# A change to a kernel

A Trainium2 kernel in raw Bass. Each change is traced through the code before it is run; then its result is given, and at the end why.

## The inputs

From the reference program:

~~~python
kernel_name = 'mk_prb_d1_jaxref_r8_713634'
_drawn_inputs = setup_inputs
def setup_inputs(seed: int=0):
    np.random.seed(seed)
    _w = jnp.asarray
    def _L0_attn_setup():
        import math
        import jax, jax.numpy as jnp
        import numpy as np
        D_MODEL = 128
        N_HEADS = 16
        HEAD_DIM = D_MODEL // N_HEADS
        def build_rope_cache(seq_len, head_dim):
            half = head_dim // 2
            inv_freq = 1.0 / 10000.0 ** (jnp.arange(half, dtype=jnp.float32) / half)
            pos = jnp.arange(seq_len, dtype=jnp.float32)
            angles = jnp.outer(pos, inv_freq)
            return (jnp.cos(angles)[None, None], jnp.sin(angles)[None, None])
        def apply_rope(x, cos, sin):
            half = x.shape[-1] // 2
            x1, x2 = (x[..., :half], x[..., half:])
            return jnp.concatenate((x1 * cos - x2 * sin, x1 * sin + x2 * cos), axis=-1)
        key = jax.random.key(seed)
        ks = jax.random.split(key, 5)
        B, S = (2, 256)
        bound = 1.0 / math.sqrt(D_MODEL)
        x = jax.random.normal(ks[0], (B, S, D_MODEL), dtype=jnp.float32)
        qkv_w = jax.random.uniform(ks[1], (3 * D_MODEL, D_MODEL), minval=-bound, maxval=bound, dtype=jnp.float32)
        qkv_b = jax.random.uniform(ks[2], (3 * D_MODEL,), minval=-bound, maxval=bound, dtype=jnp.float32)
        out_w = jax.random.uniform(ks[3], (D_MODEL, D_MODEL), minval=-bound, maxval=bound, dtype=jnp.float32)
        out_b = jax.random.uniform(ks[4], (D_MODEL,), minval=-bound, maxval=bound, dtype=jnp.float32)
        return {'x': x, 'qkv_w': qkv_w, 'qkv_b': qkv_b, 'out_w': out_w, 'out_b': out_b}
    _L0_attn_in = _L0_attn_setup()
    def _L0_ffn_setup():
        import jax, jax.numpy as jnp
        import numpy as np
        TOP_K = 2
        key = jax.random.key(seed)
        ks = jax.random.split(key, 6)
        B, S, D, F, E = (2, 256, 128, 512, 8)
        sd = 1.0 / np.sqrt(D)
        sf = 1.0 / np.sqrt(F)
        return {'x': jax.random.normal(ks[0], (B, S, D), jnp.float32), 'gate_w': jax.random.normal(ks[1], (D, E), jnp.float32) * sd, 'w1': jax.random.normal(ks[2], (E, D, F), jnp.float32) * sd, 'b1': jax.random.normal(ks[3], (E, F), jnp.float32) * 0.01, 'w2': jax.random.normal(ks[4], (E, F, D), jnp.float32) * sf, 'b2': jax.random.normal(ks[5], (E, D), jnp.float32) * 0.01}
    _L0_ffn_in = _L0_ffn_setup()
    _d = {'L0_attn_x': _L0_attn_in['x'], 'L0_attn_qkv_w': _L0_attn_in['qkv_w'], 'L0_attn_qkv_b': _L0_attn_in['qkv_b'], 'L0_attn_out_w': _L0_attn_in['out_w'], 'L0_attn_out_b': _L0_attn_in['out_b'], 'L0_ffn_gate_w': _L0_ffn_in['gate_w'], 'L0_ffn_w1': _L0_ffn_in['w1'], 'L0_ffn_b1': _L0_ffn_in['b1'], 'L0_ffn_w2': _L0_ffn_in['w2'], 'L0_ffn_b2': _L0_ffn_in['b2']}
    _x0 = _d['L0_attn_x']
    _d['L0_attn_x'] = jax.random.normal(jax.random.fold_in(jax.random.key(seed), 1), (8, 512, 128), dtype=_x0.dtype)
    del _x0
    return _d
def setup_inputs(seed=0):
    import zlib
    import numpy as np
    out = dict(_drawn_inputs(seed))
    spreads = {}
    factors = {'L0_ffn_b1': 8.0, 'L0_ffn_b2': 8.0}
    for name, (base, spread) in spreads.items():
        noise = np.random.default_rng([zlib.crc32(name.encode()), seed]).standard_normal(out[name].shape)
        drawn = base * np.exp(spread * noise) if base else spread * noise
        out[name] = jnp.asarray(drawn.astype(out[name].dtype))
    for name, factor in factors.items():
        out[name] = (out[name] * factor).astype(out[name].dtype)
    return out
~~~

## The kernel

This version passes the check below. Parts that the changes do not touch are left out, as marked.

~~~python
import math
from contextlib import ExitStack
import numpy as np
import concourse.bass as bass
from concourse import mybir
F32 = mybir.dt.float32
F32R = mybir.dt.float32r
U32, I32 = mybir.dt.uint32, mybir.dt.int32
BF16 = mybir.dt.bfloat16
ALU = mybir.AluOpType
ACT = mybir.ActivationFunctionType
AX = mybir.AxisListType
NB, S, D = 8, 512, 128
H, HD = 16, 8
HALF = HD // 2
P = 128
TJ = S // P
NT = NB * TJ
G = 4
NI = H // G
E, F = 8, 512
EPS = 1e-5
SCALE = 1.0 / math.sqrt(HD)
NEG = -1e38
# ... lines 25 to 29 left out
PW = sum(CHUNK_W)
BLOCKS = (2 * NB * S + E * (P - 1)) // P + 1
# ... lines 32 to 39 left out
PIECES = 5 * 16
# ... lines 41 to 50 left out
class Batch:
    def __init__(self, n, turn=None):
        self.n, self.turn = n, turn
    def at(self, count, each):
        return count if self.turn is None else self.turn * int(2 * each) + count
    def plus(self, k):
        return Batch(self.n + k, self.turn)
PAIRS = 6
# ... lines 59 to 70 left out
def ring_of(n):
    out = []
    for i in range(NI):
        for pair in range(PAIRS):
# ... lines 75 to 85 left out
def ring(key, b=None, where=None):
    if where == "pro":
        return RING_PRO.index(key)
# ... lines 89 to 96 stand in the diff
    START.append(START[-1] + len(slots_of(_n)))
FULL = len(slots_of(1))
assert all(len(slots_of(n)) == FULL for n in range(1, NB - 2))
def slot(key, b=None, where=None):
    if where == "pro":
        s = PRO.index(key)
# ... lines 103 to 108 left out
def block_kernel(nc, x, wqkv, qkb, vb, wo, ob, rope, gw, w1, w2, b2, route, out):
    ctx = ExitStack()
    with ctx:
        def sb(name, shape, dt=F32):
            return ctx.enter_context(nc.sbuf_tensor(name, shape, dt))
        def sem(name):
            return ctx.enter_context(nc.semaphore(name))
        acc = sb("acc", [P, NT, D])
# ... lines 117 to 119 left out
        ident = sb("ident", [P, P])
        xnT = sb("xnT", [P, NB * S])
        stacks = [sb(f"stack{p}", [P, 2, NI, S], F32R) for p in range(2)]
        stack_q, stack_k = ([t[:, w] for t in stacks] for w in range(2))
        v32 = [sb(f"v32_{p}", [P, TJ, H, 32]) for p in range(2)]
        probs = [sb(f"probs{p}", [P, G, PW]) for p in range(2)]
# ... lines 126 to 131 left out
        rope_sb = sb("rope_sb", [P, 2, S])
        w_sb = sb("w_sb", [P, 5 * D])
        wo_sb = sb("wo_sb", [P, D])
        gw_sb = sb("gw_sb", [P, E])
        qkb_sb = sb("qkb_sb", [P, 4])
        vb_sb = sb("vb_sb", [P, D])
        ob_sb = sb("ob_sb", [P, D])
# ... lines 139 to 148 left out
        zeros = sb("zeros", [32, S], F32R)
        rec = sb("rec", [P, TJ, G])
        identb = sb("identb", [P, P], BF16)
        maskb = sb("maskb", [P, 2, P], BF16)
# ... lines 153 to 155 left out
        def parts(room, *shapes):
            views, at = [], 0
            for shape in shapes:
                n = math.prod(shape)
                v = room[:, at:at + n]
                views.append(v if len(shape) == 1 else v.rearrange("p (a b) -> p a b", a=shape[0]) if len(shape) == 2
                             else v.rearrange("p (a b c) -> p a b c", a=shape[0], b=shape[1]))
                at += n
            return views
        h, w1_e, xgT, y = parts(scratch, (2, FC, P), (2, F + FC), (2, P), (TURN, D))
        h, w1_e, xgT, y = ([v[:, k] for k in range(v.shape[1])] for v in (h, w1_e, xgT, y))
        w2_e = [sb(f"w2_e{p}", [P, F + D]) for p in range(2)]
        xg = [sb(f"xg{p}", [P, D]) for p in range(TURN)]
        YB = 4
        yg = sb("yg", [P, YB, D])
        share = sb("share", [P, 2, NT])
# ... lines 172 to 180 stand in the diff
        st = ctx.enter_context(nc.psum_tensor("st", [P, ST_BANKS, 512], F32))
        wk = ctx.enter_context(nc.psum_tensor("wk", [P, SLOTS, 2, 512], F32))
        po = ctx.enter_context(nc.psum_tensor("po", [P, 512], F32))
        h_ps, y_ps, xT_ps = [st[:, k] for k in range(2)], [st[:, 2], po], [wk[:, k, 0] for k in range(2)]
        xg_dram = nc.dram_tensor("xg_dram", (BLOCKS * P, D), F32, kind="Internal").ap()
        y_dram = nc.dram_tensor("y_dram", (BLOCKS * P, D), F32, kind="Internal").ap()
        out_v = out.rearrange("b (j p) d -> p (b j) d", p=P)
        f_loaded = sem("f_loaded")
        f_blank = sem("f_blank")
# ... lines 190 to 195 left out
        f_placed = sem("f_placed")
# ... lines 197 to 209 left out
        f_sum = sem("f_sum")
        f_out = sem("f_out")
# ... lines 212 to 221 stand in the diff
        s_xn = sem("s_xn")
        s_chain = sem("s_chain")
        s_pc = sem("s_pc")
# ... lines 225 to 229 left out
        st_full = sem("st_full")
        st_free = sem("st_free")
# ... lines 232 to 237 left out
        stacked = [sem(f"stacked{i}") for i in range(NI)]
# ... lines 239 to 246 left out
        s_zero = sem("s_zero")
        s_red = sem("s_red")
# ... lines 249 to 256 left out
        s_rec = sem("s_rec")
        s_at = sem("s_at")
        x_v = x.rearrange("b (j p) d -> p b j d", p=P)
        out_v = out.rearrange("b (j p) d -> p (b j) d", p=P)
        m_dram = nc.dram_tensor("m_dram", (NI, 2, G * TJ, P), F32, kind="Internal").ap()
        N_CONST = 7 * 16
        def wait(eng, s, v):
            if not (isinstance(v, int) and v <= 0):
                eng.wait_ge(s, v)
        def qrow(t, i, r, n=HD):
            return t.rearrange("(g r) i t -> i r g t", g=G)[i, r:r + n]
        def loops(eng, step, experts):
            for n in range(NB):
                if n == EXPERTS_AT:
                    experts()
                step(Batch(n))
# ... lines 273 to 284 left out
        def blocks(eng, body, ahead):
            for n in range(TURN):
                body(Block(n), True)
            with eng.Fori(1, BLOCKS // TURN - 1) as turn:
                for n in range(TURN):
                    body(Block(n, turn), True)
            for n in range(BLOCKS - TURN, BLOCKS):
                body(Block(n), n + ahead < BLOCKS)
        def expert_of(eng, k):
            at = k.plus(0)
            return eng.value_load(expert[0:1, at:at + 1] if isinstance(at, int) else expert[0:1, bass.ds(at, 1)],
                                  min_val=0, max_val=E - 1)
        def experts_done(eng):
            eng.wait_ge(f_y, BLOCKS)
            for q in range(TURN):
                eng.wait_ge(f_ys[q], 16 * (BLOCKS // TURN))
        block = ctx.enter_context(nc.Block())
        @block.sync
        def _(sp):
            sp.dma_start(acc[:, 0:TJ, :], x_v[:, 0]).then_inc(s_x[0], 16)
            sp.dma_start(w_sb[:, :], wqkv).then_inc(s_c, 16)
            sp.dma_start(qkb_sb[:, :], qkb).then_inc(s_c, 16)
            sp.dma_start(rope_sb[:, :, :], rope).then_inc(s_c, 16)
            sp.dma_start(acc[:, TJ:2 * TJ, :], x_v[:, 1]).then_inc(s_x[1], 16)
            sp.dma_start(vb_sb[:, :], vb.partition_broadcast(P)).then_inc(s_c, 16)
            sp.dma_start(ob_sb[:, :], ob.partition_broadcast(P)).then_inc(s_c, 16)
            sp.dma_start(wo_sb[:, :], wo).then_inc(s_c, 16)
            sp.dma_start(gw_sb[:, :], gw).then_inc(s_c, 16)
            for b in range(2, NB):
                sp.dma_start(acc[:, TJ * b:TJ * b + TJ, :], x_v[:, b]).then_inc(s_x[b], 16)
            def load_xTb(b):
                p = b.n % 2
                wait(sp, s_xnT, b.at(b.n + 1, 1))
                wait(sp, v_ready, b.at(b.n - 1, 1))
                col = b.at(b.n * S, S)
                src = xnT[:, col:col + S] if isinstance(col, int) else xnT[:, bass.ds(col, S)]
                sp.dma_start(xTb[p][:, :], src).then_inc(xtb[p], 16)
            def stack(b, i):
                p = b.n % 2
                if b.n >= 2:
                    sp.wait_ge(st_full, ring(("T", i, PAIRS - 1, 1), b.plus(-2)) + 1)
                wait(sp, split, b.at(2 * b.n + 2, 2))
                wait(sp, stacked[i], b.at(PIECES * b.n, PIECES))
                src = slice(32 * i, 32 * i + 32)
                both = stacks[p][:, :, i, :]
                for dst, what in ((both[0:P:4, 0], halves[src, 2]), (both[0:P:4, 1], halves[src, 1]),
                                  (both[1:P:4], halves[src, 2:4]), (both[2:P:4], halves[src, 0:2]),
                                  (both[3:P:4, 0], zeros[:, :])):
                    sp.dma_start(dst.bitcast(F32), what.bitcast(F32)).then_inc(stacked[i], 16)
            def put_mrows(b, i):
                wait(sp, mrow_done, b.at(NI * b.n + i + 1, NI))
                sp.dma_start(m_dram[i].rearrange("r (g j) t -> (g j) r t", g=G),
                             mrow[i][:, :, :].bitcast(F32)).then_inc(mstored, 16)
                sp.wait_ge(mstored, b.at(16 * (NI * b.n + i + 1), 16 * NI))
                wait(sp, mrows[i], b.at(32 * b.n, 32))
                sp.wait_ge(stacked[i], b.at(PIECES * (b.n + 1), PIECES))
                for r in range(2):
                    sp.dma_start(stack_q[b.n % 2][3 + 4 * r:P:32, i, :].bitcast(F32),
                                 m_dram[i, r].rearrange("(g j) t -> g (j t)", g=G)).then_inc(mrows[i], 16)
            sp.dma_start(table[:, :], route).then_inc(f_route_in, 16)
            sp.wait_ge(s_zero, 1)
            sp.wait_ge(s_ones, 2)
            load_xTb(Batch(0))
# ... lines 348 to 361 stand in the diff
                    if i == 0:
                        put_mrows(b, NI - 1)
                    elif b.n + 1 < NB:
                        put_mrows(b.plus(1), i - 1)
                    if b.n + 2 < NB:
                        stack(b.plus(2), i)
                if b.n + 3 < NB:
                    load_xTb(b.plus(3))
            def experts():
                sp.wait_ge(f_scattered, 16 * 2 * NT)
# ... lines 372 to 374 left out
                store(Block(BLOCKS - 2))
                store(Block(BLOCKS - 1))
# ... lines 377 to 391 left out
            loops(sp, step, experts)
            sp.wait_ge(f_sum, 2 * NT)
            sp.wait_ge(acc_done, NB - 1)
            last = TJ * (NB - 1)
            sp.dma_start(out_v[:, 0:last, :], acc[:, 0:last, :]).then_inc(f_out, 16)
            sp.wait_ge(acc_done, NB)
            sp.dma_start(out_v[:, last:, :], acc[:, last:, :]).then_inc(f_out, 16)
# ... lines 399 to 422 stand in the diff
                pool.wait_ge(st_free, (ring(key, b.plus(-2)) if b.n > 1 else ring((*key, b.n), None, "pro")) + 1)
                wait(pool, split, b.at(2 * b.n, 2))
                a_, b_ = ev[:, 2 * k], ev[:, 2 * k + 1]
                nc.gpsimd.tensor_tensor(a_, a_, rope_sb[:, 0], ALU.mult).then_inc(s_rp, 1)
# ... lines 427 to 439 stand in the diff
                                             xn[:, t, :], None).then_inc(f_scattered, 16)
            def gather(n):
                t, c = divmod(n, 2)
                wait(pool, f_sum, n - YB + 1)
                nc.gpsimd.indirect_dma_start(yg[:, n % YB, :], None, y_dram[:, :],
                                             bass.IndirectOffsetOnAxis(place[:, c, t:t + 1], 0)).then_inc(f_yg[n % YB], 16)
            def step(b):
                for i in range(NI):
                    gpar = i % 2
                    period = NI * b.n + i
                    for u in range(PAIRS):
# ... lines 451 to 453 left out
                        if c < 2:
                            v = probs[gpar][:, 2 * gp:2 * gp + 2, at:at + P]
                            pat = [[0, 2], [1, P]]
                            nc.gpsimd.affine_select(out=v, in_=v, pattern=pat, compare_op=ALU.is_ge, fill=0.0,
                                                    base=0, channel_multiplier=-1).then_inc(masked, 1)
                        else:
                            for k in range(2):
                                v = probs[gpar][:, 2 * gp:2 * gp + 2, at + 256 * k:at + 256 * k + P]
                                last = nc.gpsimd.affine_select(out=v, in_=v, pattern=[[0, 2], [1, P]],
                                                               compare_op=ALU.is_ge, fill=0.0, base=0,
                                                               channel_multiplier=-1)
# ... lines 465 to 467 left out
                    if b.n < EXPERTS_AT:
                        if period == 0:
                            pool.wait_ge(f_placed, 1)
                            pool.wait_ge(f_blanked, 16 * (BLOCKS // CLEAR))
# ... lines 472 to 476 left out
            loops(pool, step, lambda: experts_done(pool))
        @block.scalar
        def _(act):
            def evac_qk(b, k, where=None):
                wait(act, roped, b.at(2 * (b.n - 1) + k + 1, 2))
                for h in range(2):
# ... lines 483 to 485 left out
                    nc.scalar.activation(ev[:, m], st[:, n % ST_BANKS, :], ACT.Identity, bias=qkb_sb[:, m:m + 1]).then_inc(st_free, 1)
            def evac_plain(key, b, where, dst, done, count):
                w, n = slot(key, b, where)
                act.wait_ge(wk_full[w], n)
                nc.scalar.activation(dst, wk[:, w, 0, :], ACT.Copy).then_inc(done, 1)
                act.wait_ge(done, count)
                act.sem_inc(wk_free[w], 1)
            act.wait_ge(s_c, N_CONST)
            for b in range(2):
                evac_plain(("XT", b), None, "pro", xnT[:, S * b:S * b + S], s_xnT, b + 1)
            for b in range(2):
                evac_qk(Batch(b), 0, "pro")
                evac_qk(Batch(b), 1, "pro")
            for b in range(2, NB):
                evac_plain(("XT", b), None, "pro", xnT[:, S * b:S * b + S], s_xnT, b + 1)
# ... lines 501 to 509 left out
            def exps(b, i, pair):
                gp, c = divmod(pair, 3)
                group = NI * b.n + i
                if pair == 0:
                    wait(act, pv_done, b.at(group - 1, NI))
                if pair == 0 and group == 1:
                    act.wait_ge(f_shares, 1)
                    act.wait_ge(f_blanked, 16 * (BLOCKS // CLEAR))
                at, w = CHUNK_AT[c], CHUNK_W[c]
                for h in range(2):
                    n = ring(("T", i, pair, h), b)
                    act.wait_ge(st_full, n + 1)
                    nc.scalar.activation(probs[i % 2][:, 2 * gp + h, at:at + w], st[:, n % ST_BANKS, 0:w],
                                         ACT.Exp, scale=SCALE).then_inc(st_free, 1)
            def step(b):
                most = b.n + 2 < NB
                for i in range(NI):
                    if b.n == EXPERTS_AT - 1 and i == 2:
                        act.wait_ge(f_scattered, 16 * 2 * NT)
# ... lines 529 to 535 left out
                    if b.n == EXPERTS_AT - 1 and i == 3:
                        nc.scalar.dma_start(w2_sb[:, :, 0:F], w2).then_inc(f_loaded, 16)
                        nc.scalar.dma_start(w2_sb[:, :, F:], b2.partition_broadcast(P)).then_inc(f_loaded, 16)
# ... lines 539 to 569 left out
            nc.scalar.activation(lead[:, :], lead[:, :], ACT.Exp).then_inc(f_exp, 1)
            loops(act, step, experts)
            evac_o(Batch(NB - 1), NI - 1)
            evac_at(Batch(NB - 1), None, "epi")
        @block.vector
        def _(dve):
            chain = [0]
            def link(ins):
                chain[0] += 1
                ins.then_inc(s_chain, 1)
                dve.wait_ge(s_chain, chain[0])
            for t in v32:
                nc.vector.memset(t[:, :, :, :], 0.0).then_inc(s_vz, 1)
# ... lines 583 to 607 stand in the diff
                    wait(dve, stacked[p], b.at(PIECES * b.n, PIECES))
                nc.vector.tensor_copy(high[k], qk[:, k]).then_inc(s_hi, 1)
                dve.wait_ge(s_hi, b.at(2 * b.n + k + 1, 2))
                nc.vector.tensor_tensor(low[k], qk[:, k], high[k].bitcast(F32), ALU.subtract).then_inc(split, 1)
            def put_v(b, key, key_b, where):
                bank, n = slot(key, key_b, where)
                dve.wait_ge(wk_full[bank], n)
                wait(dve, pv_done, b.at(NI * (b.n - 1), NI))
                src = wk[:, bank, 0, :].rearrange("p (j h d) -> p j h d", j=TJ, h=H)
                bias = vb_sb[:, :].rearrange("p (h d) -> p h d", h=H).unsqueeze(1).to_broadcast([P, TJ, H, HD])
                nc.vector.tensor_tensor(v32[b.n % 2][:, :, :, 0:HD], src, bias, ALU.add).then_inc(v_ready, 1)
                dve.wait_ge(v_ready, b.at(b.n + 1, 1))
                dve.sem_inc(wk_free[bank], 1)
            def maxima(b, key_b, i, pair, where=None, turns=False):
                gp, c = divmod(pair, 3)
                if pair == 0:
                    wait(dve, s_mt, b.at(NI * b.n + i - 1, NI))
                w, n = slot(("S", i, pair), key_b, where)
                dve.wait_ge(wk_full[w], n)
                g = slice(2 * gp, 2 * gp + 2)
                if c == 0:
                    dst, src = part[i % 2][:, g, :], wk[:, w, :, 0:3 * P].rearrange("p h (u k) -> p h u k", u=3)
                else:
                    dst, src = nm[i % 2][:, g, c + 1], wk[:, w, :, 0:(c + 2) * P]
                if turns:
                    nc.vector.tensor_reduce(dst, src, AX.X, ALU.max, negate=True).then_inc(s_red, 1)
                else:
                    nc.vector.tensor_reduce(dst, src, AX.X, ALU.max, negate=True).then_inc(wk_free[w], 1)
                if pair == 5:
                    dve.wait_ge(wk_free[w], n)
                    nc.vector.tensor_copy(nm[i % 2][:, :, 0], part[i % 2][:, :, 0]).then_inc(nm_done, 1)
                    nc.vector.tensor_tensor(nm[i % 2][:, :, 1], part[i % 2][:, :, 1], part[i % 2][:, :, 2],
                                            ALU.min).then_inc(nm_done, 1)
            def max_rows(b, key, key_b, i, where):
                w, n = slot(key, key_b, where)
                dve.wait_ge(wk_full[w], n)
                wait(dve, mrows[i], b.at(32 * b.n, 32))
                src = wk[0:G * TJ, w, 0, 3 * P:4 * P]
                nc.vector.tensor_copy(mrow[i][:, 0, :], src).then_inc(s_mh, 1)
                dve.wait_ge(s_mh, b.at(NI * b.n + i + 1, NI))
                nc.vector.tensor_tensor(mrow[i][:, 1, :], src, mrow[i][:, 0, :].bitcast(F32),
                                        ALU.subtract).then_inc(mrow_done, 1)
                dve.wait_ge(mrow_done, b.at(NI * b.n + i + 1, NI))
                dve.sem_inc(wk_free[w], 1)
            def norm(b, key, key_b, i, where=None):
# ... lines 653 to 660 left out
                nc.vector.tensor_tensor(dst, src[:, :, :, 0:HD], rec[:, :, :].unsqueeze(3).to_broadcast([P, TJ, G, HD]),
                                        ALU.mult).then_inc(attn_done, 1)
                dve.wait_ge(attn_done, b.at(NI * b.n + i + 1, NI))
                dve.sem_inc(wk_free[bank], 1)
            def add_out(b, key_b, where=None):
                bank, n = slot("OP", key_b, where)
                dve.wait_ge(wk_full[bank], n)
                wait(dve, f_sum, GATHERS * (NI * (b.n + 1 - EXPERTS_AT) + 2) if key_b else 2 * NT)
                row = b.at(TJ * b.n, TJ)
                t = acc[:, row:row + TJ, :] if isinstance(row, int) else acc[:, bass.ds(row, TJ), :]
                nc.vector.tensor_tensor(t, wk[:, bank, 0, :].rearrange("p (j d) -> p j d", j=TJ), t,
                                        ALU.add).then_inc(acc_done, 1)
# ... lines 673 to 682 stand in the diff
            nc.vector.tensor_copy(logits[:, :, :], wk[:, bank, 0, 0:NT * E].rearrange("p (t e) -> p t e", e=E)).then_inc(wk_free[bank], 1)
            dve.wait_ge(wk_free[bank], n)
            dve.wait_ge(s_xr, NB)
            links = [0]
            def link(ins):
                links[0] += 1
                ins.then_inc(f_route, 1)
                dve.wait_ge(f_route, links[0])
            def along_e(v):
                return v.unsqueeze(2).to_broadcast([P, NT, E])
            prefers = prefer.unsqueeze(1).to_broadcast([P, NT, E])
            dve.wait_ge(f_route_in, 16)
            scores = logits
            for c in range(2):
                link(nc.vector.tensor_reduce(best[:, c], scores[:, :, :], AX.X, ALU.max))
                link(nc.vector.tensor_tensor(tmp[:, :, :], scores[:, :, :], along_e(best[:, c]), ALU.is_equal))
                link(nc.vector.tensor_tensor(tmp[:, :, :], tmp[:, :, :], prefers, ALU.mult))
                link(nc.vector.tensor_reduce(share[:, c], tmp[:, :, :], AX.X, ALU.max))
                link(nc.vector.tensor_tensor(chosen[:, c], prefers, along_e(share[:, c]), ALU.is_equal))
                if c == 0:
                    link(nc.vector.scalar_tensor_tensor(lower[:, :, :], chosen[:, 0], -3e38, logits[:, :, :],
                                                        ALU.mult, ALU.add))
# ... lines 705 to 717 stand in the diff
                nc.vector.tensor_copy(sums[2 + k][:, :, :], wk[:, bank, 0, k * NT * E:(k + 1) * NT * E].rearrange(
# ... lines 719 to 732 stand in the diff
            b, step = 0, 1
            while step < E:
                nc.vector.tensor_copy(ends[1 - b][:, 0:step], ends[b][:, 0:step])
# ... lines 736 to 749 stand in the diff
            nc.vector.tensor_scalar(expert[:, :], expert_f[:, :], float(E - 1), None, ALU.min).then_inc(f_experts, 1)
            dve.wait_ge(f_exp, 1)
            link(nc.vector.tensor_scalar(share[:, 1], lead[:, :], 1.0, None, ALU.add))
            link(nc.vector.reciprocal(share[:, 0], share[:, 1]))
            nc.vector.tensor_tensor(share[:, 1], share[:, 0], lead[:, :], ALU.mult).then_inc(f_shares, 1)
# ... lines 755 to 761 left out
            def finish(k):
                dve.wait_ge(f_down, k.plus(1))
                wait(dve, f_ys[k.q], k.landed(-1))
                nc.vector.tensor_tensor(y[k.q][:, :], y_ps[k.p][:, 0:D], w2_e[k.p][:, F:], ALU.add).then_inc(f_y, 1)
# ... lines 766 to 781 left out
            def add_expert(n):
# ... lines 783 to 785 left out
                nc.vector.scalar_tensor_tensor(acc[:, t, :], yg[:, n % YB, :], share[:, c, t:t + 1], acc[:, t, :],
                                               ALU.mult, ALU.add).then_inc(f_sum, 1)
            def step(b):
                more, most = b.n + 1 < NB, b.n + 2 < NB
                for i in range(NI):
                    for pair in range(PAIRS):
                        if more:
                            maxima(b.plus(1), b, i, pair, None, pair == 1)
                        if pair == 1 and more:
                            dve.wait_ge(s_red, b.at(NI * b.n + i + NI, NI))
# ... lines 796 to 815 left out
        def _(pe):
            def fill(key, b, where=None):
# ... lines 818 to 820 left out
            def scores(b, key_b, i, pair, where=None, turns=None):
                gp, c = divmod(pair, 3)
                q, k = stack_q[b.n % 2], stack_k[b.n % 2]
                w = fill(("S", i, pair), key_b, where)
                if turns is not None:
                    of, ti = turns
                    pe.wait_ge(nm_done, of.at(2 * (NI * of.n + ti + 1), 2 * NI))
                    nc.tensor.matmul(wk[0:G * TJ, w, 0, 3 * P:4 * P], nm[ti % 2][:, :, :].rearrange("p g j -> p (g j)"),
                                     ident[:, :], start=True, stop=True, skip_group_check=True).then_inc(s_mt, 1)
                if b.n >= NB:
                    pe.wait_ge(s_mt, of.at(NI * of.n + ti + 1, NI))
                    pe.sem_inc(wk_full[w], 1)
                    return
                for at, j in ([(0, 0), (P, 1)] if c == 0 else [(0, c + 1)]):
                    for h in range(2):
                        g = 2 * gp + h
                        r, width = slice(32 * g, 32 * g + 32), (j + 1) * P
                        nc.tensor.matmul(wk[:, w, h, at:at + width], q[r, i, j * P:j * P + P], k[r, i, 0:width],
                                         start=at == 0, stop=False, skip_group_check=True)
                for h in range(2):
                    if c == 0:
                        diag, mask = wk[:, w, h, :].rearrange("p (a t) -> p a t", a=2)[:, :, 0:P], maskb[:, :, :]
                    else:
                        diag, mask = wk[:, w, h, (c + 1) * P:(c + 2) * P], maskb[:, 0, :]
                    last = nc.tensor.matmul(diag, identb[:, :], mask, start=False, stop=True, skip_group_check=True)
                last.then_inc(wk_full[w], 1)
# ... lines 847 to 909 left out
            def project_out(b, key_b, where=None):
                pe.wait_ge(st_free, ring("AT", key_b.plus(0) if key_b else None, where) + 1)
                bank = fill("OP", key_b, where)
                for j in range(TJ):
                    last = nc.tensor.matmul(wk[:, bank, 0, j * D:j * D + D], attnT[:, j * P:j * P + P], wo_sb[:, :],
# ... lines 915 to 918 left out
            def turn_x(b):
                pe.wait_ge(s_xn, TJ * (b + 1))
                bank = fill(("XT", b), None, "pro")
# ... lines 922 to 928 stand in the diff
            for b in (Batch(0), Batch(1)):
                for k in range(2):
# ... lines 931 to 956 stand in the diff
                for i in range(NI):
                    prev, weighs = (b if i else b.plus(-1)), i > 0 or b.n > 0
                    if more:
                        wait_stack(b1, i)
                    for pair in range(PAIRS):
                        scores_t(b, i, pair)
                        turned = (b if i == 0 else b1, (i - 1) % NI) if pair == 1 else None
                        if more or pair == 1 and i == 0:
                            scores(b1, b, i, pair, None, turned)
# ... lines 966 to 983 left out
            def turn_xg(k):
                pe.wait_ge(f_xg[k.q], k.landed())
                wait(pe, f_xTs, k.plus(-1))
                nc.tensor.transpose(xT_ps[k.p][:, 0:P], xg[k.q][:, :], ident[:, :]).then_inc(f_xT, 1)
# ... lines 988 to 1059 left out
~~~

## The check

Each version is built for the chip and then run in the instruction-level simulator with its race detector on. The run must end, and the outputs must be finite and agree with the reference within bounds. A version can fail by a data race, a semaphore race, a deadlock, NaN or inf, wrong values, a read of memory that it has not written, or a refusal by the build. The simulator fills memory that was never written with NaN and refuses most reads of bytes that still belong to an earlier tile. The race detector takes semaphore waits and drains, with what follows from them, as order. Queue order serves between TensorE's matmuls and transposes, except in the row-tile case below; on another engine it does not order a compute instruction's write after an earlier compute instruction's read, whatever the distance. It also counts as data races, when nothing orders them, two engines on one PSUM bank and 32-partition quadrant, reads included; two matmuls from different row tiles of one tiling mode into one bank and quadrant; and two Pool instructions in which different Q7 cores both read or both write the same 16 partitions, the cores being counted from each operand's start partition. A wait on an engine's compute instruction covers its earlier compute instructions. Most reads of SBUF or PSUM bytes last written under another tensor's name are refused, padding included.

## Change 1, to the kernel above

~~~diff
--- before.py
+++ after.py
@@ -89,8 +89,10 @@
     if where == "epi":
         return RING_START[NB]
     return b.at(RING_START[b.n] + ring_of(b.n).index(key), RING_FULL)
-PRO = [("XT", 0), ("XT", 1), ("V", 0)]
-PRO += [("XT", b) for b in range(2, NB)] + ["GT"] + [("S", i, p) for i in range(NI) for p in range(PAIRS)] + ["CT"]
+def _s(i):
+    return [("S", i, p) for p in range(PAIRS)]
+PRO = [("XT", 0), ("XT", 1), ("V", 0), ("XT", 2), ("XT", 3)] + _s(0) + [("XT", 4), ("XT", 5)] + _s(1)
+PRO += [("XT", 6), ("XT", 7), "GT"] + _s(2) + ["CT"] + _s(3)
 EPI = ["N", "OP"]
 START = [len(PRO)]
 for _n in range(NB):
@@ -172,9 +174,9 @@
         place = sb("place", [P, 2, NT], U32)
         expert = sb("expert", [P, BLOCKS], I32)
         blocks_i = sb("blocks_i", [P, E], I32)
-        chosen, lower, tmp, either, sums, beyond, blank, table, best, lead, ends, starts, expert_f, place_f = parts(
-            probs[1][:, :, :].rearrange("p g w -> p (g w)"), (2, NT, E), (NT, E), (NT, E), (NT, E), (4, NT, E), (BLOCKS, E),
-            (6, D), (E + BLOCKS + 2 * P,), (2, NT), (NT,), (2, E), (E,), (BLOCKS,), (2, NT))
+        chosen, picked, lower, tmp, either, sums, beyond, blank, table, best, lead, ends, starts, expert_f, totals = parts(
+            probs[1][:, :, :].rearrange("p g w -> p (g w)"), (2, NT, E), (2, NT, E), (NT, E), (NT, E), (NT, E), (4, NT, E), (BLOCKS, E),
+            (6, D), (E + BLOCKS + 2 * P,), (2, NT), (NT,), (2, E), (E,), (BLOCKS,), (E,))
         sums, ends = [sums[:, k] for k in range(4)], [ends[:, k] for k in range(2)]
         prefer, number = table[:, 0:E], table[:, E:E + BLOCKS]
         ones, above = table[:, E + BLOCKS:E + BLOCKS + P], table[:, E + BLOCKS + P:]
@@ -212,10 +214,12 @@
         f_route_in = sem("f_route_in")
         f_counts = sem("f_counts")
         f_shares = sem("f_shares")
+        f_starts = sem("f_starts")
+        f_rank = sem("f_rank")
+        s_ident = sem("s_ident")
         s_x = [sem(f"s_x{b}") for b in range(NB)]
         s_c = sem("s_c")
         s_ones = sem("s_ones")
-        s_consts = sem("s_consts")
         s_stat = sem("s_stat")
         s_eps = sem("s_eps")
         s_rstd = sem("s_rstd")
@@ -348,14 +352,15 @@
             load_xTb(Batch(1))
             for i in range(NI):
                 stack(Batch(0), i)
-            for i in range(NI):
-                stack(Batch(1), i)
-            load_xTb(Batch(2))
             sp.wait_ge(f_blank, 1)
             for k in range(0, BLOCKS, CLEAR):
                 sp.dma_start(xg_dram[k * P:(k + CLEAR) * P, :].rearrange("(k p) d -> p k d", p=P),
                              blank[:, :, :]).then_inc(f_blanked, 16)
-            for i in range(NI - 1):
+            put_mrows(Batch(0), 0)
+            for i in range(NI):
+                stack(Batch(1), i)
+            load_xTb(Batch(2))
+            for i in range(1, NI - 1):
                 put_mrows(Batch(0), i)
             def step(b):
                 for i in range(NI):
@@ -399,24 +404,29 @@
             sp.wait_ge(f_out, 32)
         @block.gpsimd
         def _(pool):
-            for t in stack_k:
-                nc.gpsimd.memset(t.bitcast(F32), 1.0).then_inc(s_ones, 1)
-            nc.gpsimd.memset(zeros[:, :].bitcast(F32), 0.0).then_inc(s_zero, 1)
             nc.gpsimd.memset(ident[:, :], 0.0).then_inc(s_pc, 1)
-            nc.gpsimd.memset(maskb[:, :, :], 0.0).then_inc(s_pc, 1)
             nc.gpsimd.memset(half[:, :], -0.5).then_inc(s_pc, 1)
-            nc.gpsimd.memset(blank[:, :, :], 0.0).then_inc(f_blank, 1)
-            pool.wait_ge(s_pc, 3)
+            pool.wait_ge(s_pc, 2)
             nc.gpsimd.affine_select(out=ident[:, :], in_=ident[:, :], pattern=[[-1, P]], compare_op=ALU.not_equal,
-                                    fill=1.0, base=0, channel_multiplier=1).then_inc(s_pc, 1)
-            nc.gpsimd.affine_select(out=maskb[:, :, :], in_=maskb[:, :, :], pattern=[[0, 2], [-1, P]],
-                                    compare_op=ALU.is_ge, fill=NEG, base=0, channel_multiplier=1).then_inc(s_pc, 1)
-            pool.wait_ge(s_pc, 5)
-            nc.gpsimd.tensor_copy(identb[:, :], ident[:, :]).then_inc(s_consts, 1)
-            for b in range(NB):
+                                    fill=1.0, base=0, channel_multiplier=1).then_inc(s_ident, 1)
+            def root(b):
                 pool.wait_ge(s_eps, b + 1)
                 nc.gpsimd.tensor_tensor(rstd[:, TJ * b:TJ * b + TJ], rstd[:, TJ * b:TJ * b + TJ], half[:, :],
                                         ALU.pow).then_inc(s_rstd, 1)
+            root(0)
+            nc.gpsimd.memset(maskb[:, :, :], 0.0).then_inc(s_pc, 1)
+            pool.wait_ge(s_pc, 3)
+            nc.gpsimd.affine_select(out=maskb[:, :, :], in_=maskb[:, :, :], pattern=[[0, 2], [-1, P]],
+                                    compare_op=ALU.is_ge, fill=NEG, base=0, channel_multiplier=1).then_inc(s_pc, 1)
+            pool.wait_ge(s_ident, 1)
+            nc.gpsimd.tensor_copy(identb[:, :], ident[:, :]).then_inc(s_pc, 1)
+            root(1)
+            nc.gpsimd.memset(blank[:, :, :], 0.0).then_inc(f_blank, 1)
+            nc.gpsimd.memset(zeros[:, :].bitcast(F32), 0.0).then_inc(s_zero, 1)
+            root(2)
+            for t in stack_k:
+                nc.gpsimd.memset(t.bitcast(F32), 1.0).then_inc(s_ones, 1)
+            root(3)
             pool.wait_ge(s_c, N_CONST)
             def rope_qk(b, k):
                 key = ("QK"[k], 1)
@@ -427,13 +437,42 @@
                 nc.gpsimd.tensor_tensor(b_, b_, rope_sb[:, 1], ALU.mult).then_inc(s_rp, 1)
                 pool.wait_ge(s_rp, b.at(4 * b.n + 2 * k + 2, 4))
                 nc.gpsimd.tensor_tensor(qk[:, k], a_, b_, ALU.add).then_inc(roped, 1)
-            for b in range(2):
-                rope_qk(Batch(b), 0)
-                rope_qk(Batch(b), 1)
+            rope_qk(Batch(0), 0)
+            root(4)
+            rope_qk(Batch(0), 1)
+            root(5)
+            root(6)
+            root(7)
+            rope_qk(Batch(1), 0)
+            rope_qk(Batch(1), 1)
             for b in range(NB):
                 pool.wait_ge(s_xn, TJ * (b + 1))
                 t = acc[:, TJ * b:TJ * b + TJ, :]
                 nc.gpsimd.tensor_tensor(t, t, ob_sb[:, :].unsqueeze(1).to_broadcast([P, TJ, D]), ALU.add).then_inc(s_xr, 1)
+            links = [0]
+            def link(ins):
+                links[0] += 1
+                ins.then_inc(f_rank, 1)
+                pool.wait_ge(f_rank, links[0])
+            pool.wait_ge(f_counts, 2)
+            a, step, upto = 0, 1, sums[2]
+            while step < NT:
+                nc.gpsimd.tensor_copy(sums[a][:, 0:step, :], upto[:, 0:step, :])
+                link(nc.gpsimd.tensor_tensor(sums[a][:, step:, :], upto[:, step:, :], upto[:, :NT - step, :], ALU.add))
+                upto, a, step = sums[a], 1 - a, 2 * step
+            rank = sums[a]
+            link(nc.gpsimd.tensor_tensor(rank[:, :, :], upto[:, :, :], sums[2][:, :, :], ALU.subtract))
+            link(nc.gpsimd.tensor_tensor(rank[:, :, :], rank[:, :, :], sums[3][:, :, :], ALU.add))
+            pool.wait_ge(f_starts, 1)
+            link(nc.gpsimd.tensor_tensor(rank[:, :, :], rank[:, :, :], starts[:, :].unsqueeze(1).to_broadcast([P, NT, E]), ALU.add))
+            for c in range(2):
+                link(nc.gpsimd.tensor_tensor(picked[:, c], rank[:, :, :], chosen[:, c], ALU.mult))
+            width = E
+            while width > 1:
+                width //= 2
+                link(nc.gpsimd.tensor_tensor(picked[:, :, :, 0:width], picked[:, :, :, 0:width],
+                                             picked[:, :, :, width:2 * width], ALU.add))
+            nc.gpsimd.tensor_copy(place[:, :, :], picked[:, :, :, 0]).then_inc(f_placed, 1)
             def scatter(n):
                 t, c = divmod(n, 2)
                 nc.gpsimd.indirect_dma_start(xg_dram[:, :], bass.IndirectOffsetOnAxis(place[:, c, t:t + 1], 0),
@@ -583,25 +622,21 @@
             dve.wait_ge(s_vz, 2)
             for t in v32:
                 nc.vector.memset(t[:, :, :, HD:HD + 1], 1.0).then_inc(s_vz, 1)
-            for b in range(NB):
+            def measure(b):
                 dve.wait_ge(s_x[b], 16)
-                for j in range(TJ):
-                    t = TJ * b + j
+                for t in range(TJ * b, TJ * b + TJ):
                     nc.vector.bn_stats(stats[:, t, :], acc[:, t, :]).then_inc(s_stat, 1)
                 dve.wait_ge(s_stat, TJ * (b + 1))
-                for j in range(TJ):
-                    t = TJ * b + j
+                for t in range(TJ * b, TJ * b + TJ):
                     nc.vector.bn_aggr(mv[:, t, :], stats[:, t, :]).then_inc(s_mv, 1)
                 dve.wait_ge(s_mv, TJ * (b + 1))
                 nc.vector.tensor_scalar_add(rstd[:, TJ * b:TJ * b + TJ], mv[:, TJ * b:TJ * b + TJ, 1],
                                             EPS).then_inc(s_eps, 1)
+            def normalise(b):
                 dve.wait_ge(s_rstd, b + 1)
-                for j in range(TJ):
-                    t = TJ * b + j
+                for t in range(TJ * b, TJ * b + TJ):
                     nc.vector.tensor_scalar(xn[:, t, :], acc[:, t, :], mv[:, t, 0:1], rstd[:, t:t + 1],
                                             ALU.subtract, ALU.mult).then_inc(s_xn, 1)
-                if b == 1:
-                    pass
             def split_qk(b, k):
                 dve.wait_ge(roped, b.at(2 * b.n + k + 1, 2))
                 for p in range(NI):
@@ -673,10 +708,35 @@
                 dve.wait_ge(acc_done, b.at(b.n + 1, 1))
                 dve.sem_inc(wk_free[bank], 1)
             b0, b1 = Batch(0), Batch(1)
+            measure(0)
+            measure(1)
+            normalise(0)
+            measure(2)
+            normalise(1)
+            measure(3)
+            normalise(2)
+            measure(4)
+            normalise(3)
             split_qk(b0, 0)
+            put_v(b0, ("V", 0), None, "pro")
+            measure(5)
             split_qk(b0, 1)
-            put_v(b0, ("V", 0), None, "pro")
+            normalise(4)
+            measure(6)
+            normalise(5)
+            measure(7)
+            normalise(6)
+            normalise(7)
+            def first_maxima(i):
+                for pair in range(PAIRS):
+                    turns = pair == 1 and i > 0
+                    maxima(b0, None, i, pair, "pro", turns)
+                    if turns:
+                        dve.wait_ge(s_red, i)
+                        max_rows(b0, ("S", i, 1), None, i - 1, "pro")
+            first_maxima(0)
             split_qk(b1, 0)
+            first_maxima(1)
             split_qk(b1, 1)
             bank, n = slot("GT", None, "pro")
             dve.wait_ge(wk_full[bank], n)
@@ -705,13 +765,7 @@
                     scores = lower
             nc.vector.tensor_tensor(either[:, :, :], chosen[:, 0], chosen[:, 1], ALU.add).then_inc(f_either, 1)
             nc.vector.tensor_tensor(lead[:, :], best[:, 1], best[:, 0], ALU.subtract).then_inc(f_lead, 1)
-            for i in range(NI):
-                for pair in range(PAIRS):
-                    turns = pair == 1 and i > 0
-                    maxima(b0, None, i, pair, "pro", turns)
-                    if turns:
-                        dve.wait_ge(s_red, i)
-                        max_rows(b0, ("S", i, 1), None, i - 1, "pro")
+            first_maxima(2)
             bank, n = slot("CT", None, "pro")
             dve.wait_ge(wk_full[bank], n)
             for k in range(2):
@@ -719,14 +773,8 @@
                     "p (t e) -> p t e", e=E)).then_inc(f_counts, 1)
             dve.wait_ge(f_counts, 2)
             dve.sem_inc(wk_free[bank], 1)
-            link(nc.vector.tensor_copy(sums[0][:, :, :], sums[2][:, :, :]))
-            a, step = 0, 1
-            while step < NT:
-                nc.vector.tensor_copy(sums[1 - a][:, 0:step, :], sums[a][:, 0:step, :])
-                link(nc.vector.tensor_tensor(sums[1 - a][:, step:, :], sums[a][:, step:, :], sums[a][:, :NT - step, :], ALU.add))
-                a, step = 1 - a, 2 * step
-            upto, rank = sums[a], sums[1 - a]
-            link(nc.vector.tensor_scalar(blocks_i[:, :], upto[:, NT - 1, :], float(P - 1), None, ALU.add))
+            link(nc.vector.tensor_reduce(totals[:, :], sums[2][:, :, :].rearrange("p t e -> p e t"), AX.X, ALU.add))
+            link(nc.vector.tensor_scalar(blocks_i[:, :], totals[:, :], float(P - 1), None, ALU.add))
             link(nc.vector.tensor_scalar(blocks_i[:, :], blocks_i[:, :], int(math.log2(P)), None, ALU.arith_shift_right))
             link(nc.vector.tensor_copy(ends[0][:, :], blocks_i[:, :]))
             link(nc.vector.tensor_copy(starts[:, :], ends[0][:, :]))
@@ -736,14 +784,8 @@
                 link(nc.vector.tensor_tensor(ends[1 - b][:, step:], ends[b][:, step:], ends[b][:, :E - step], ALU.add))
                 b, step = 1 - b, 2 * step
             link(nc.vector.tensor_tensor(starts[:, :], ends[b][:, :], starts[:, :], ALU.subtract))
-            link(nc.vector.tensor_scalar(starts[:, :], starts[:, :], float(P), None, ALU.mult))
-            link(nc.vector.tensor_tensor(rank[:, :, :], upto[:, :, :], sums[2][:, :, :], ALU.subtract))
-            link(nc.vector.tensor_tensor(rank[:, :, :], rank[:, :, :], sums[3][:, :, :], ALU.add))
-            link(nc.vector.tensor_tensor(rank[:, :, :], rank[:, :, :], starts[:, :].unsqueeze(1).to_broadcast([P, NT, E]), ALU.add))
-            for c in range(2):
-                link(nc.vector.tensor_tensor(tmp[:, :, :], rank[:, :, :], chosen[:, c], ALU.mult))
-                link(nc.vector.tensor_reduce(place_f[:, c], tmp[:, :, :], AX.X, ALU.add))
-            nc.vector.tensor_copy(place[:, :, :], place_f[:, :, :]).then_inc(f_placed, 1)
+            nc.vector.tensor_scalar(starts[:, :], starts[:, :], float(P), None, ALU.mult).then_inc(f_starts, 1)
+            first_maxima(3)
             link(nc.vector.tensor_tensor(beyond[:, :, :], number.unsqueeze(2).to_broadcast([P, BLOCKS, E]),
                                          ends[b][:, :].unsqueeze(1).to_broadcast([P, BLOCKS, E]), ALU.is_ge))
             link(nc.vector.tensor_reduce(expert_f[:, :], beyond[:, :, :], AX.X, ALU.add))
@@ -922,7 +964,7 @@
                 for j in range(TJ):
                     last = nc.tensor.transpose(wk[:, bank, 0, j * P:j * P + P], xn[:, TJ * b + j, :], ident[:, :])
                 last.then_inc(wk_full[bank], 1)
-            pe.wait_ge(s_consts, 1)
+            pe.wait_ge(s_ident, 1)
             turn_x(0)
             turn_x(1)
             pe.wait_ge(s_c, N_CONST)
@@ -931,26 +973,35 @@
                     project(b, k, "pro")
                 if b.n == 0:
                     project_v(b, ("V", 0), None, "pro")
-            for b in range(2, NB):
-                turn_x(b)
+            def wait_stack(b, i):
+                pe.wait_ge(stacked[i], b.at(PIECES * (b.n + 1), PIECES))
+            def first_scores(i):
+                wait_stack(Batch(0), i)
+                for pair in range(PAIRS):
+                    scores(Batch(0), None, i, pair, "pro", (Batch(0), i - 1) if pair == 1 and i > 0 else None)
+            turn_x(2)
+            turn_x(3)
+            pe.wait_ge(s_ones, 2)
+            pe.wait_ge(s_pc, 5)
+            first_scores(0)
+            turn_x(4)
+            turn_x(5)
+            first_scores(1)
+            turn_x(6)
+            turn_x(7)
             bank = fill("GT", None, "pro")
             pe.wait_ge(s_xnT, NB)
             for t in range(NT):
                 last = nc.tensor.matmul(wk[:, bank, 0, t * E:t * E + E], xnT[:, t * P:t * P + P], gw_sb[:, :],
                                         start=True, stop=True)
             last.then_inc(wk_full[bank], 1)
-            pe.wait_ge(s_ones, 2)
-            def wait_stack(b, i):
-                pe.wait_ge(stacked[i], b.at(PIECES * (b.n + 1), PIECES))
-            for i in range(NI):
-                wait_stack(Batch(0), i)
-                for pair in range(PAIRS):
-                    scores(Batch(0), None, i, pair, "pro", (Batch(0), i - 1) if pair == 1 and i > 0 else None)
+            first_scores(2)
             bank = fill("CT", None, "pro")
             pe.wait_ge(f_either, 1)
             flat = either[:, :, :].rearrange("p t e -> p (t e)")
             nc.tensor.matmul(wk[:, bank, 0, 0:NT * E], ones, flat, start=True, stop=True)
             nc.tensor.matmul(wk[:, bank, 0, NT * E:2 * NT * E], above, flat, start=True, stop=True).then_inc(wk_full[bank], 1)
+            first_scores(3)
             def step(b):
                 more, most = b.n + 1 < NB, b.n + 2 < NB
                 b1, b2 = b.plus(1), b.plus(2)
~~~

### Trace

1. The diff, in order.
 - `PRO` interleaves XT, S, GT and CT keys.
 - `probs[1]` views gain `picked` and `totals`, and lose `place_f`.
 - Semaphores `f_starts`, `f_rank`, `s_ident` are new; `s_consts` goes.
 - SP: blanking DMAs, then `put_mrows(Batch(0), 0)`, come ahead of `stack(Batch(1), i)`.
 - Pool: constants and `root(b)` are interleaved; the ropes are mixed with roots; rank and place move here.
 - DVE: `measure`/`normalise` are split, `first_maxima(i)` is spread, rank work is removed, `totals` and `f_starts` are added.
 - PE: waits on `s_ident` and `s_pc`, `first_scores(i)` is spread among the turns.

2. `PRO`: does the length or slot parity break? Length was 3+6+1+24+1 = 35. Now it is 5+6+2+6+3+6+1+6 = 35. PE fills XT0, XT1, V, XT2, XT3, S0, XT4, XT5, S1, XT6, XT7, GT, S2, CT, S3, the same order. PSUM holds 8 banks: `st` three, `wk` two slots of two banks, and `po` one. V is index 2; `put_v` frees it ahead of the fill two keys later. DVE consumes S0, S1, GT, S2, CT, S3 in that order, and ACT consumes the XTs in order. The sequences agree.

3. `probs[1]` room: BLOCKS = 9208//128+1 = 72. The views are chosen 512, picked 512, lower/tmp/either 768, sums 1024, beyond 576, blank 768, table 336, best 64, lead 32, ends 16, starts 8, expert_f 72, totals 8, which is 4696 elements. The mask code uses blocks at `at + 256 * k` in chunk 2. Causal widths 512+384+256+128 give PW = 1280, hence G·PW = 5120. It fits under that inferred width. No SBUF growth follows.

4. Pool constants: `s_pc` goes ident 1, half 2, maskb 3, its select 4, identb 5. `pool.wait_ge(s_pc, 2)` covers the ident memset and `half`. `identb` copies after `s_ident` 1. PE's transposes read ident after `s_ident` 1, and mask matmuls come after `s_pc` 5, which needs all five. Closed.

5. Can DVE and Pool block each other over the roots? `root(0)` needs `measure(0)`, and `normalise(0)` follows it. `root(4)` sits between `rope_qk(b0,0)` and `rope_qk(b0,1)`; `measure(4)` is before `split_qk(b0, 0)`. `split_qk(b0, 1)` needs roped 2, hence `root(4)`, already fed. `root(7)` needs `measure(7)`, which follows `normalise(5)`, and that needs only `root(5)`. Then `rope_qk(b1,0)` needs split 2, set earlier. No cycle.

6. SP: `put_mrows(Batch(0), 0)` waits `mrow_done` 1, produced in `first_maxima(1)` at pair 1. That needs PE's `first_scores(1)` and nm_done 2 from `first_maxima(0)`. `split_qk(b1, 0)` in between needs `stacked[p]` 80, already issued by SP before the blanking. PE's XT4 and XT5 need ACT, whose `evac_qk(b1, 1)` waits roped 2. None of this needs `stack(Batch(1))`. Closed.

7. CT: `either` comes before `first_maxima(2)`. PE waits `f_either` after `first_scores(2)`, and DVE copies CT before `first_maxima(3)`. Closed.

8. Pool rank: who writes sums[2] and sums[3]? DVE does, with `f_counts` 2, which Pool waits. Trips at step 1, 2, 4, 8, 16 write sums[0], 1, 0, 1, 0; the end has `upto` = sums[0] and rank = sums[1], distinct. Exclusive prefix = upto − sums[2], then + sums[3] and + starts after `f_starts` 1. The picked tree halves 8 to 1 in place with a link per trip. All operands are in SBUF, so the Pool bar on PSUM is respected. Values come out right. `totals` reduces over 32 tiles, equal to the old `upto[:, NT - 1]`.

9. Who overwrites this region next? ACT's `exps(b0, 1, 0)` writes `probs[1]` heads 0 and 1. Its guard is `if pair == 0 and group == 1: act.wait_ge(f_shares, 1)` plus `f_blanked`. In the old code DVE issued rank, place and then `f_shares` in one queue, so `f_shares` covered the readers. Now the last readers are on Pool: `chosen` in the mult, `picked` in the tree and in the `place` copy. DVE's path to `f_shares` is `f_starts`, `first_maxima(3)`, beyond, `f_experts`, `f_exp`, shares. It waits on neither `f_rank` nor `f_placed`.

10. Bytes: pair 0, head 0 writes elements 0..511, all of `chosen`. Head 1 writes 1280..1791, tmp and either. Pair 1 at 512, width 384, writes 512..895 in `picked` and 1792..2175, covering sums[0] and part of sums[1]. These are exactly what Pool is using.

11. Does some other chain order it? `wait(act, pv_done, b.at(group - 1, NI))` is a wait for 0 and is skipped. Group 0's weighing with V follows `weighs = i > 0 or b.n > 0`, so it starts in PE's i = 1, whose loop opens with `scores_t(b, i, pair)` ahead of it. Thus Pool's `masked` for group 0, which queues behind `f_placed`, is not needed for the first T scores of group 1. The `mrows[1]` data comes from DVE and SP. `stack(b1)` needs split 4, hence roped 4, which Pool gives before the rank block. `s_xr` also precedes it. `f_blanked` comes from blanking that precedes it too. `evac_qk` of batch 2 waits at most roped 4. The only printed waiter on `f_placed` is Pool itself.

12. ACT's lines 501 to 509 and 529 to 535, and PE's 966 to 983, are left out, but the diff leaves them unchanged; before it no ACT wait on Pool's rank had any purpose. The Trainium skill's "Trainium Architecture — The Big Picture" says engines run in parallel and synchronize only through semaphores, so Pool's reads of `chosen` and ACT's Exp write are unordered.

13. Remaining: scatters read `place` after `f_placed` in Pool; `share` and `expert` stay on DVE. These add nothing.

14. Ranking: the build and the prologue are expected to complete, with counts and slots agreeing. The missing edge between Pool's placement work in `probs[1]` and ACT's `exps(b0, 1, …)` would be reported by a happens-before detector on any timing. Wrong places would be only a possible consequence. The forecast is a data race, with a small reserve for an edge in the left-out lines.

Verdict before the run: it fails with a data race (chance of passing: 14 in 100).

### Result

The version failed with a data race.

~~~text
RaceCondition: Single-core race (core 0)
WRITE(probs1) without proper synchronization with prior op READ(probs1) which is Pool instruction #57, but this WRITE is only synchronized with Pool instructions through #43.
Prior Instruction I-784 :  PL TensorTensor wait:S[f_rank]>=8 out=[dt.float32@probs1_set+512:[[5120, 128], [1, 256]]] in=[dt.float32@probs1_set+2048:[[5120, 128], [1, 256]], dt.float32@probs1_set:[[5120, 128], [1, 256]]] op=AluOpType.mult  update:S[f_rank]++1
Current Instruction I-1853 : ACT Activation wait:S[st_full]>=23 out=[dt.float32@probs1_set:[[5120, 128], [1, 512]]] in=[dt.float32@st_set+512:[[1536, 128], [1, 512]], 0, 0.35355339059327373, 0] func=ActivationFunctionType.Exp  update:S[st_free]++1
~~~

## Trying a fix

Step 9 found it. Pool #57, waiting `f_rank>=8`, is the c = 0 mult: picked at 512, rank at 2048, `chosen` at 0. #43 is 14 instructions earlier, the last `s_xr` add. ACT's 512-wide Exp needs `f_placed`, whose `place` copy ends Pool's use of `probs[1]`.

~~~diff
--- before.py
+++ after.py
@@ -554,4 +554,5 @@
                 if pair == 0 and group == 1:
                     act.wait_ge(f_shares, 1)
+                    act.wait_ge(f_placed, 1)
                     act.wait_ge(f_blanked, 16 * (BLOCKS // CLEAR))
                 at, w = CHUNK_AT[c], CHUNK_W[c]
~~~

`f_placed` is raised by the `place` copy, so the wait covers every earlier Pool access to `probs[1]`; `f_shares` and `f_blanked` still cover DVE and the blanking DMAs. Pool's rank block needs `f_counts` and `f_starts`, both given without group 1's Exp, so no cycle is visible. The count stays 1 and no space is added. The main risk is a second fault, in the reordered prologue or left-out lines, that this race hid. Chance of passing: 84 in 100.

The patched version passed the check.

The run confirms that with `act.wait_ge(f_placed, 1)` the check passes; it was not run on a chip. This cures the race. It orders pair 0 later than its bytes require: pair 0 alone needed only `f_rank` 10, raised by the second mult, so its overlap with the `picked` tree and the `place` copy is given up. By step 10's offsets pair 1 writes into `picked`, so it has to wait for the `place` copy in any case. "ends Pool's use of `probs[1]`" is too wide: Pool's `affine_select` masks it again later.

## Why change 1 failed

Before the change, DVE ran the rank and place work in one queue ahead of the instruction that raises `f_shares`, so ACT's one wait covered those readers. The deciding rule is in the Trainium skill's "Trainium Architecture — The Big Picture": engines synchronize only through semaphores. A chip is exposed too: an early Exp can overwrite `chosen` or sums and corrupt `place` (not run).

The trace in hindsight. The forecast was right, by the true cause. Steps 9 to 11 decided it. False words: step 10, "These are exactly what Pool is using". Head 1's elements 1280 to 1791 are tmp and either, which the Pool block does not touch; `chosen`, `picked` and sums are the overlaps. The message confirms the row of 5120 that step 3 inferred. Step 10's pair 1 offsets and step 12's claim about ACT rested on left-out lines; the result settles that no hidden edge ordered the reported pair, and the patched version that one wait was enough.

To carry over. When work on a shared scratch region moves to another engine, take each later access that conflicts with the moved reads or writes and check that what it waits on still follows their completion, rather than only the engine that used to run them.
